# A change to a kernel

A Trainium2 kernel in raw Bass. Each change is traced through the code before it is run; then its result is given, and at the end why.

## The inputs

The reference program's inputs, by name, type and shape:

~~~text
x: float32 [4, 512, 512]
ctx_2048: float32 [4, 1601, 512]
L0_attn_Wi: float32 [512, 512]
L0_attn_Wf: float32 [512, 512]
L0_attn_Wg: float32 [512, 512]
L0_attn_Wo: float32 [512, 512]
L0_attn_gnorm_w: float32 [512]
L0_xattn_Wq: float32 [512, 512]
L0_xattn_Wk: float32 [512, 512]
L0_xattn_Wv: float32 [512, 512]
L0_ffn_w_ln1: float32 [512]
L0_ffn_wq: float32 [512, 512]
L0_ffn_bq: float32 [512]
L0_ffn_wk: float32 [512, 512]
L0_ffn_bk: float32 [512]
L0_ffn_wv: float32 [512, 512]
L0_ffn_bv: float32 [512]
L0_ffn_wo: float32 [512, 512]
L0_ffn_w_ln2: float32 [512]
L0_ffn_w_router: float32 [512, 8]
L0_ffn_w_gate_e: float32 [8, 512, 352]
L0_ffn_w_up_e: float32 [8, 512, 352]
L0_ffn_w_down_e: float32 [8, 352, 512]
L0_ffn_w_sh_gate: float32 [512, 1408]
L0_ffn_w_sh_up: float32 [512, 1408]
L0_ffn_w_sh_down: float32 [1408, 512]
L0_ffn_w_sh_eg: float32 [512, 1]
~~~

## The kernel

This version passes the check below. Parts that the changes do not touch are left out, as marked.

~~~python
import math
from contextlib import ExitStack
import numpy as np
import concourse.bass as bass
from concourse import mybir
F32 = mybir.dt.float32
F32R = mybir.dt.float32r
BF16 = mybir.dt.bfloat16
ALU = mybir.AluOpType
ACT = mybir.ActivationFunctionType
AX_X = mybir.AxisListType.X
P = 128
B, T, H = 4, 512, 512
KC = H // P
TT = T // P
N = 512
XH, XD = 32, 16
# ... lines 18 to 21 left out
HG = 4
NG = HH // HG
SPLIT_ROWS = 6 * XD
SH, SD = 16, 32
NEXP, MI, SI = 8, 352, 1408
# ... lines 27 to 30 left out
UNIT_BUFS = 4
class Count:
    def __init__(self, eng, sem, base=0):
        self.eng, self.sem, self.base, self.n = eng, sem, base, 0
# ... lines 35 to 54 left out
    def sem(self, *names):
        got = [self.nc.alloc_semaphore(self.tag + n) for n in names]
        self.sems += got
        return got if len(got) > 1 else got[0]
# ... lines 59 to 96 left out
class CrossStart:
    LOADED, SPLIT, MEANS, ROOTS = 4, 2, 3, 2
    def __init__(self, E):
        U = KC * H
# ... lines 101 to 104 left out
        self.raw = E.tile("c_unit", 14 * U, UNIT_BUFS, H)
        self.c_raw = E.tile("c_raw", 15 * U, self.LOADED, KC, P)
        self.ms, self.rr = (E.tile(f"c_roots{i}", 16 * U + i * UNIT_BUFS * XH, UNIT_BUFS, XH) for i in range(2))
class LayerNorm:
    STEPS = 3 * TT
# ... lines 110 to 139 left out
def hgrn(nc, X, ident, d):
    with ExitStack() as stack:
        m = Memory(nc, stack, "r_")
        U = KC * H
        E = Region(nc, m, "E", 16 * U + 2 * UNIT_BUFS * XH)
# ... lines 145 to 178 left out
        s_whi, s_wlo, s_x, s_xhi, s_xlo = m.sem("whi", "wlo", "x", "xhi", "xlo")
        s_gate, s_sig, s_v, s_free, s_o = m.sem("gate", "sig", "v", "free", "o")
        s_og, s_ohi, s_olo, s_acc = m.sem("og", "ohi", "olo", "acc")
        s_y, s_ss, s_z, s_ms, s_r, s_ve, s_rstd = m.sem("y", "ss", "z", "ms", "r", "ve", "rstd")
# ... lines 183 to 229 left out
        def _(pool):
# ... lines 231 to 233 left out
            def squares(n):
                b, t = divmod(n, KC)
                pool.wait_ge(s_o, n + 1)
                if n:
                    pool.wait_ge(s_acc, n)
                if t == 0:
                    pool.tensor_tensor(sumsq[:, 0, :], o[:, n % 2, :], o[:, n % 2, :], ALU.mult).then_inc(s_acc, 1)
                else:
                    own.done(pool.tensor_tensor(osq[:], o[:, n % 2, :], o[:, n % 2, :], ALU.mult))
                    own.wait()
                    if t == 1 and b:
                        pool.wait_ge(s_ss, b)
                    pool.tensor_tensor(sumsq[:, t % 2, :], sumsq[:, (t - 1) % 2, :], osq[:], ALU.add).then_inc(s_acc, 1)
# ... lines 247 to 457 left out
        def _(pe):
            pe.wait_ge(s_const, 2)
            keep_busy(pe, ss_bank, ident, 44)
            def gate(n, g):
                b, t = divmod(n, KC)
                ts = slice(t * P, (t + 1) * P)
                old = 3 * n + g - 5
# ... lines 465 to 539 left out
        self.kind, self.i, self.index, self.nth = kind, i, index, nth
        self.normalise = []
# ... lines 542 to 554 left out
        self.items, self.nths, self.of = [], {"X": TT}, {}
# ... lines 556 to 558 left out
        at = {p.index: p for p in self.items}
# ... lines 560 to 566 left out
        self.normalise = [[] for _ in self.fill]
# ... lines 568 to 571 left out
        nth = self.nths[kind] = self.nths.get(kind, 0) + 1
        self.items.append(Piece(kind, i, len(self.items), nth))
        self.of[kind, i] = self.items[-1]
# ... lines 575 to 683 left out
def cross_attention(nc, X, regions, first, begun, ident, d):
    line = Timeline()
# ... lines 686 to 689 left out
    CB, PB, RB, VB = 4, 3, 4, 6
# ... lines 691 to 698 left out
    with ExitStack() as stack:
        m = Memory(nc, stack, "c_")
        R, S, A, Q = regions
        sw_hi, sw_lo, h_hi, h_lo, qk_hi, qk_lo = first
        N = Region(nc, m, "N", 2 * UNIT_BUFS * XH)
# ... lines 704 to 712 left out
        c_raw, raw = begun.c_raw, begun.raw
        assert (CB, RB) == (begun.LOADED, UNIT_BUFS)
        at = PB * HG * T
# ... lines 716 to 731 left out
        ss = m.sb("ss", [P, TT])
# ... lines 733 to 735 left out
        rec = m.sb("rec", [P, TT * HG])
        on = sq[:, 0:TT * HG * XD].rearrange("p (q e) -> p q e", e=XD)
# ... lines 738 to 748 left out
        s_put, s_x, s_t, s_q, s_k, s_v = m.sem("put", "x", "t", "q", "k", "v")
# ... lines 750 to 757 left out
        s_ss, s_sms, s_srr, s_xs, s_hhi, s_hlo = m.sem("ss", "sms", "srr", "xs", "hhi", "hlo")
# ... lines 759 to 768 left out
        def _(sp):
# ... lines 770 to 800 left out
            def load_quad(q, first, last, s_done):
# ... lines 802 to 813 left out
                sp.dma_start(vq[:, buf, first:last].rearrange("p l h e -> p l (h e)"), vd[b, :, first:last, g * HG * VW:(g + 1) * HG * VW]).then_inc(s_done, 16)
# ... lines 815 to 830 left out
                    if (piece.kind, piece.i) == ("T", line.unit_of("KV", tile)):
# ... lines 832 to 835 left out
            for k in range(BLOCKS):
# ... lines 837 to 844 left out
                if k == line.ahead:
                    sp.wait_ge(s_put, last_turn.index + 1)
# ... lines 847 to 859 left out
        def _(pool):
# ... lines 861 to 865 left out
            def split(job):
                _, n = line.kind_of(job)
                pool.wait_ge(s_c[n % CB], 16 * (n // CB))
                pool.wait_ge(s_put, line.of[line.kind_of(job - 2)].index + 1)
# ... lines 870 to 882 left out
            for piece in line.items:
# ... lines 884 to 893 left out
                if piece is last_turn:
                    pool.wait_ge(s_put, last_products.index + 1)
# ... lines 896 to 917 left out
        def _(act):
            def high_part(n):
# ... lines 920 to 922 left out
                act.wait_ge(s_put, line.of[line.kind_of(job - 2)].index + 1)
                act.activation(c_hi[:, job % 2], c_raw[:, n % CB], ACT.Copy).then_inc(s_chi, 1)
# ... lines 925 to 927 left out
            for n in range(line.EARLY):
                if n == 4:
                    act.wait_ge(s_w, 16)
                    act.activation(w_hi[:, :, H:2 * H], w_raw[:], ACT.Copy).then_inc(s_whi, 1)
# ... lines 932 to 935 left out
                unit, src = line.unit_of("KV", n), bank_of(piece)
                act.wait_ge(s_put, piece.index + 1)
                if n % CT % 2 == 0 and unit >= RB:
                    act.wait_ge(s_put, turned_before(unit))
                act.activation(raw[:, unit % RB, n % CT % 2 * HD:n % CT % 2 * HD + HD], src[:, 0:HD], ACT.Copy).then_inc(s_k, 1)
                if v_stored(n):
                    act.wait_ge(s_vst[v_buf(n)], 16 * v_stored(n))
                act.activation(vt[:, v_buf(n), :, 0:XD], src[:, HD:H].rearrange("p (h e) -> p h e", e=XD), ACT.Copy).then_inc(s_v, 1)
# ... lines 944 to 950 left out
        def _(dve):
            own = Count(dve, s_own)
            heads = lambda ap: ap.rearrange("p (h e) -> p h e", e=XD)
            def mean_square(unit):
                w = width(unit)
                n = w // XD
                src = raw[:, unit % RB, 0:w]
# ... lines 958 to 964 left out
            def normalise(unit):
                w = width(unit)
                dve.wait_ge(s_r, unit + 1)
                src = heads(raw[:, unit % RB, 0:w])
                dve.tensor_tensor(src, src, rr[:, unit % RB, 0:w // XD].unsqueeze(2).to_broadcast([P, w // XD, XD]), ALU.mult).then_inc(s_kn, 1)
# ... lines 970 to 977 left out
            def take(piece, early, units):
                i, src = piece.i, bank_of(piece)
                if piece.kind != "KV" or not early:
                    dve.wait_ge(s_put, piece.index + 1)
                if piece.kind == "X":
                    job = line.job_of("Q", i)
                    chunks = src[:].rearrange("p (k t) -> p k t", k=KC)
                    if job >= 2:
                        dve.wait_ge(s_put, line.of[line.kind_of(job - 2)].index + 1)
                    own.done(dve.tensor_copy(c_hi[:, job % 2], chunks))
                    own.wait()
                    dve.tensor_tensor(c_lo[:, job % 2], chunks, c_hi[:, job % 2], ALU.subtract).then_inc(s_x, 1)
                if piece.kind == "Q" and i >= TT:
                    unit = line.unit_of("Q", i)
                    dve.wait_ge(s_put, turned_before(unit))
                    dve.tensor_copy(raw[:, unit % RB], src[:]).then_inc(s_q, 1)
                    dve.wait_ge(s_q, i + 1)
                if piece.kind == "KV" and not early:
                    unit = line.unit_of("KV", i)
                    if i % CT % 2 == 0:
                        dve.wait_ge(s_put, turned_before(unit))
                    at = i % CT % 2 * HD
                    dve.tensor_copy(raw[:, unit % RB, at:at + HD], src[:, 0:HD]).then_inc(s_k, 1)
                    if v_stored(i):
                        dve.wait_ge(s_vst[v_buf(i)], 16 * v_stored(i))
                    dve.tensor_copy(vt[:, v_buf(i), :, 0:XD], heads(src[:, HD:H])).then_inc(s_v, 1)
# ... lines 1004 to 1023 left out
                if piece.kind == "O":
# ... lines 1025 to 1028 left out
                    dve.tensor_tensor(on, src[:].rearrange("p (q e) -> p q e", e=32)[:, :, 0:XD],
                                      rec[:].unsqueeze(2).to_broadcast([P, TT * HG, XD]), ALU.mult).then_inc(s_o, 1)
# ... lines 1031 to 1034 left out
                if piece.kind == "H":
                    dve.wait_ge(s_small, 32)
                    dve.tensor_scalar(h_hi[:, i, :], src[:], w1[:, i:i + 1], None, ALU.mult).then_inc(s_hhi, 1)
                    dve.wait_ge(s_hhi, i + 1)
                    dve.scalar_tensor_tensor(h_lo[:, i, :], src[:], w1[:, i:i + 1], h_hi[:, i, :], ALU.mult, ALU.subtract).then_inc(s_hlo, 1)
                if piece.kind == "A" and i % line.QUARTERS == line.QUARTERS - 1:
# ... lines 1041 to 1045 left out
                    dve.tensor_scalar(qk[:, i], src[:], bqk[:, i, step:step + 1], None, ALU.add).then_inc(s_qb, 1)
# ... lines 1047 to 1065 left out
            def self_attention_ahead(j):
                if 0 <= j < TT:
                    own.done(dve.tensor_tensor(sq[:], X[:, j], X[:, j], ALU.mult))
                    own.wait()
                    dve.tensor_reduce(ss[:, j:j + 1], sq[:], AX_X, ALU.add).then_inc(s_ss, 1)
                    dve.wait_ge(s_ss, j + 1)
                if j == TT - 1:
                    dve.tensor_scalar(sms[:], ss[:], 1.0 / H, 1e-6, ALU.mult, ALU.add).then_inc(s_sms, 1)
# ... lines 1074 to 1080 left out
            dve.sem_inc(s_x, TT)
# ... lines 1082 to 1094 left out
            for k in range(BLOCKS + 3):
                if k < BLOCKS:
                    for t in line.sums[k]:
                        if t % CT == CT - 1:
                            q = t // CT
                            dve.wait_ge(s_pv, t + 1)
                            if q:
                                dve.wait_ge(s_put, line.of["O", q - 1].index + 1)
# ... lines 1103 to 1124 left out
        def _(pe):
            def emptied(piece):
# ... lines 1127 to 1134 left out
                else:
                    pe.wait_ge({"X": s_x, "Q": s_q, "T": s_t, "O": s_o}[piece.kind], piece.nth)
            def put(piece):
# ... lines 1138 to 1142 left out
                if piece.kind == "X":
                    if i >= (B - 1) * TT:
                        pe.wait_ge(s_norm, LayerNorm.STEPS)
                    for c in range(KC):
                        mm = pe.transpose(dst[:, c * P:(c + 1) * P], X[:, i, c * P:(c + 1) * P], ident[:])
                if piece.kind in ("Q", "KV"):
                    buf = line.job_of(piece.kind, i) % 2
                    lhs = (lambda c: c_hi[:, buf, c, :], lambda c: c_lo[:, buf, c, :])
                    if piece.kind == "Q":
                        pe.wait_ge(s_x, i + 1)
# ... lines 1153 to 1186 left out
                mm.then_inc(s_put, 1)
            def scores(u):
                t = u // 2
                q, kt = divmod(t, CT)
                if u % 2 == 0:
                    if q == 0 and kt in line.FIRST:
                        pe.wait_ge(s_first[line.FIRST.index(kt)], 16 * (HG + 1 + (HG // 2 if kt == 0 else 0)))
                    if q == 1 and kt in line.SECOND:
                        pe.wait_ge(s_second[line.SECOND.index(kt)], 16 * (HG + 1 + (HG // 2 if kt == 0 else 0)))
# ... lines 1196 to 1213 left out
            pe.sem_inc(s_put, TT)
# ... lines 1215 to 1230 left out
def first_step(regions):
    R, S, _, Q = regions
    w_hi = [R.tile(f"s_hi{i}", 2 * i * KC * H, KC, H, dt=F32R) for i in range(3)]
    w_lo = [R.tile(f"s_lo{i}", (2 * i + 1) * KC * H, KC, H, dt=F32R) for i in range(3)]
# ... lines 1235 to 1237 left out
def experts_input(regions):
    R, _, A, _ = regions
    hi = [R.tile(f"g_hi{b}", 2 * b * KC * T, KC, T, dt=F32R) for b in range(B - 1)] + [A.tile("g_hi", 0, KC, T, dt=F32R)]
    lo = [R.tile(f"g_lo{b}", (2 * b + 1) * KC * T, KC, T, dt=F32R) for b in range(B - 1)] + [A.tile("g_lo", KC * T, KC, T, dt=F32R)]
    return hi, lo
def experts_start(regions):
    S = regions[1]
    at = 2 * KC * MI
# ... lines 1246 to 1249 left out
class Item:
    def __init__(self, kind, n, i, index, nth, bank, old):
        self.kind, self.n, self.i, self.index, self.nth, self.bank, self.old = kind, n, i, index, nth, bank, old
HEADS_AT_ONCE = P // SD
ROUNDS = ((0,), (1, 3), (2,))
MAXIMA = ((3,), (2, 0), (1,))
NR = len(ROUNDS)
# ... lines 1257 to 1262 stand in the diff
        self.items, self.counts, self.spare, self.user = [], {}, 0, {}
        self.values = [self.item("V", 0, t) for t in VALUES[0:3]]
        self.turn = [self.item("T", 0, 0)]
        self.early, self.late = [], []
        for n in range(self.N):
            b, c = divmod(n, KC)
            self.early.append([])
            self.late.append([])
            for r in range(NR):
                early, late = [], []
                product = lambda kind, at, i: early.append(self.item(kind, at, i))
                if c == 0 and b and r == 1:
                    product("V", b, VALUES[2])
                if c == 3 and r == 1 and b + 1 < B:
                    product("V", b + 1, VALUES[0])
                if r < 2 and n + 2 < self.N:
                    product("A", n + 2, r)
                if c == 0 and r == 2:
# ... lines 1281 to 1294 stand in the diff
                if c == 1 and r == 2 and b:
# ... lines 1296 to 1304 stand in the diff
                self.late[n].append(late)
            if n + 1 < self.N:
                self.turn.append(self.item("T", n + 1, 0))
        self.ahead = [self.item("G", B - 2, k) for k in range(KC)]
        self.last = [self.item("O", B - 1, t) for t in range(TT)]
        self.behind = [self.item("G", B - 1, k) for k in range(KC)]
        self.end = [self.item(kind, n, 0) for kind, n in (("R", B - 2), ("L", B - 3), ("R", B - 1), ("L", B - 2), ("L", B - 1))]
        self.roots = [("H", 1), ("H", 2), ("O", 0), ("H", 3), ("O", 1), ("O", 2), ("O", 3)]
    def root(self, kind, b):
        return self.roots.index((kind, b))
    def item(self, kind, n, i):
        nth = self.counts[kind] = self.counts.get(kind, 0) + 1
        if kind == "G" and n >= B - 2:
            bank = i
        elif kind == "R" and n == B - 1:
            bank = HEADS_AT_ONCE
        else:
            bank = 6 + self.spare % 2
            self.spare += 1
        self.items.append(Item(kind, n, i, len(self.items), nth, bank, self.user.get(bank)))
        self.user[bank] = self.items[-1]
        return self.items[-1]
    def find(self, kind, n, i):
        return next(x for x in self.items if (x.kind, x.n, x.i) == (kind, n, i))
def self_attention(nc, X, regions, first, ahead, hx, slots, ident, ident16, d):
    HPC = P // SD
    SCALE = SD ** -0.5
    RING = KC + 2
    line = Steps()
    STEPS = line.N
    widths = (T, T, T - ROUNDS[2][0] * P)
    with ExitStack() as stack:
        m = Memory(nc, stack, "s_")
        R, S, A, Q = regions
        w_hi, w_lo, h_hi, h_lo, qk_hi, qk_lo = first
        U = Region(nc, m, "U", 8 * KC * MI)
# ... lines 1341 to 1344 left out
        x_in = [R.tile(f"s_in{i}", i * KC * H, TT, H) for i in (4, 5)]
# ... lines 1346 to 1355 left out
        pT = A.tile("s_pT", 0, 2, HPC, T)
        a_hi, a_lo = (A.tile(f"s_a{i}", (2 * HPC + i * RING) * T, RING, T, dt=F32R) for i in range(2))
        xs = A.tile("s_xs", (2 * HPC + 2 * RING) * T, TT, H)
        wo_raw = pT[:, 1]
        a = U.tile("s_a", AREA + FULL, T)
# ... lines 1361 to 1367 stand in the diff
        stats, mv = A.tile("s_stats", at, TT, 6), A.tile("s_mv", at + 32, TT, 2)
        ve, rstd = A.tile("s_ve", at + 48, TT), A.tile("s_rstd", at + 56, TT)
        psum, bank = m.banks()
        s_apart = m.sem("apart")
        s_bank, o_bank, sum_bank = bank[0:HPC], bank[4], bank[5]
        bank_of = lambda item: bank[item.bank]
        s_const, s_zero, s_ones, s_ld, s_filled = m.sem("const", "zero", "ones", "ld", "filled")
        s_hx = m.sem(*[f"hx{t}" for t in range(TT)])
        s_w = m.sem("w")
        s_whi, s_wlo = m.sem("whi", "wlo")
        s_xd, s_uphi, s_uplo = m.sem("xd", "uphi", "uplo")
# ... lines 1379 to 1389 stand in the diff
        def _(sp):
            sp.dma_start(wo_raw, d["wo"].rearrange("(k p) n -> p k n", p=P)).then_inc(s_w, 16)
            for dst, src in ((bqk[:], d["bqk"]), (sin, d["sin"].rearrange("p (a n) -> p a n", a=2)), (cos, d["cos"]), (w1[:], d["w1"]), (bv[:], d["bv"])):
                sp.dma_start(dst, src).then_inc(s_ld, 16)
# ... lines 1394 to 1396 left out
            for b in range(B):
                if b == 2:
                    sp.wait_ge(s_put, line.find("V", B - 1, VALUES[3]).index + 1)
# ... lines 1400 to 1403 left out
                    sp.wait_ge(s_put, line.find("A", STEPS - 1, 1).index + 1)
# ... lines 1405 to 1409 left out
                for t in range(TT):
                    if b == B - 1 and t >= 2:
                        sp.wait_ge(s_xd, t - 1)
                    else:
                        sp.wait_ge(s_xs, line.root("O", b) * TT + t + 1)
# ... lines 1415 to 1420 left out
        def _(pool):
# ... lines 1422 to 1425 left out
            def inverse_root(kind, b):
                u = line.root(kind, b)
                pool.wait_ge(s_ms, u + 1)
                if u:
                    pool.wait_ge(s_xs, u * TT)
                pool.tensor_tensor(rr, ms, half, ALU.pow).then_inc(s_r, 1)
# ... lines 1432 to 1442 left out
            pool.memset(half, -0.5).then_inc(s_const, 1)
            pool.wait_ge(s_const, 3)
            for n in range(2, STEPS):
                for i in range(2):
# ... lines 1447 to 1454 stand in the diff
                    pool.tensor_copy(qk_hi[:, n % 2, i], rot[:, i]).then_inc(s_hi, 1)
# ... lines 1456 to 1461 stand in the diff
            for b in (B - 2, B - 1):
                inverse_root("O", b)
        @block.scalar
        def _(act):
            def squares(kind, b, ts):
                u = line.root(kind, b)
                for t in ts:
                    if u or t:
                        act.wait_ge(s_ss, u * TT + t)
                    if u and t == 0:
                        act.wait_ge(s_ms, u)
                    if (kind, b) == ("H", B - 1):
                        act.wait_ge(s_norm, LayerNorm.STEPS)
# ... lines 1475 to 1481 stand in the diff
                apart(act, s_r, u + 1, s_apart)
                for t in ts:
                    if kind == "H" and b > 2:
                        act.wait_ge(s_hx[t], 16 * (b - 2))
                    src = X[:, b * TT + t] if kind == "H" else xs[:, t]
# ... lines 1487 to 1494 stand in the diff
                    if item.n == B - 2:
                        act.wait_ge(s_put, line.find("G", 1, KC - 1).index + 1)
                    if item.n == B - 1:
                        act.wait_ge(s_pv, STEPS * NR)
                    act.activation(g_hi[item.n][:, item.i, :], src, ACT.Copy, scale=w2[:, item.i:item.i + 1]).then_inc(s_ghi, 1)
                if item.kind == "H":
                    act.activation(h_hi[:, item.i, :], src, ACT.Copy, scale=w1[:, item.i:item.i + 1]).then_inc(s_hhi, 1)
                if item.kind == "A":
                    r = 2 * (item.n - 2) + item.i
                    if r >= 2:
                        act.wait_ge(s_tc, r - 1)
                        act.wait_ge(s_turned, r - 1)
                    c = item.n % KC
                    act.activation(qk[:, item.i], src, ACT.Identity, bias=bqk[:, item.i, c:c + 1]).then_inc(s_qb, 1)
                if item.kind == "V":
                    act.activation(v[:, item.i, :], src, ACT.Copy).then_inc(s_vs, 1)
                if item.kind == "T":
                    if item.n:
                        act.wait_ge(s_st, NR * item.n)
                    act.activation(negm[:], src, ACT.Copy, scale=-1.0).then_inc(s_ng, 1)
            def high_output(n):
                act.wait_ge(s_a, n + 1)
                if n >= RING:
                    act.wait_ge(s_put, line.find("O", (n - RING) // KC, TT - 1).index + 1)
                act.activation(a_hi[:, n % RING, :], a[:], ACT.Identity, bias=bv[:, n % KC:n % KC + 1]).then_inc(s_ahi, 1)
            for item in line.values[0:2]:
                take(item)
            act.wait_ge(s_w, 16)
            act.activation(w_hi[3], wo_raw, ACT.Copy).then_inc(s_whi, 1)
            take(line.values[2])
            take(line.turn[0])
            act.wait_ge(s_ld, 80)
            for n in range(STEPS):
                b, c = divmod(n, KC)
                if n == STEPS - 2:
                    act.wait_ge(s_ahead, 64)
                    act.activation(wr_hi, wr, ACT.Copy).then_inc(s_wrhi, 1)
                for r in range(NR):
                    act.wait_ge(s_st, n * NR + r + 1)
                    act.wait_ge(s_pv, n * NR + r)
                    act.activation(pT[:, 0, :, 0:widths[r]], psum[:, 0:HPC, 0:widths[r]], ACT.Exp, scale=SCALE).then_inc(s_ex, 1)
                    if n == 0 and r == 0:
                        act.wait_ge(s_wlo, 1)
                    if c == 1 and r < 2 and b + 1 < B:
# ... lines 1539 to 1558 stand in the diff
                ts = slice(t * P, (t + 1) * P)
                act.wait_ge(s_a, STEPS + t)
                act.activation(a_hi[:, (STEPS - 1) % RING, ts], a[:, ts], ACT.Identity, bias=bv[:, KC - 1:KC]).then_inc(s_ahi, 1)
                take(line.ahead[t])
            act.wait_ge(s_pv, STEPS * NR)
            act.wait_ge(s_tc, 2 * (STEPS - 2))
            act.wait_ge(s_sin, 2 * (STEPS - 2))
            for j in range(2):
                act.activation(up_hi[:, 0, j, :, 0:CHUNKS[0] * P], up_raw[:, j, :, 0:CHUNKS[0] * P], ACT.Copy).then_inc(s_uphi, 1)
            squares("O", B - 1, range(TT))
            normalise("O", B - 1, (0, 1))
            for item in line.behind:
                take(item)
        @block.vector
        def _(dve):
            def selectors():
                dve.memset(sel[:].bitcast(F32), 0.0).then_inc(s_zero, 1)
                dve.wait_ge(s_zero, 2)
                for j in range(HPC):
                    dve.memset(sel[SD * j:SD * j + 1, :].bitcast(F32), 1.0).then_inc(s_zero, 1)
            def mean(kind, b):
                u = line.root(kind, b)
                dve.wait_ge(s_ss, u * TT + TT)
                if u:
                    dve.wait_ge(s_r, u)
                dve.tensor_scalar(ms, ss, 1.0 / H, 1e-6, ALU.mult, ALU.add).then_inc(s_ms, 1)
            def take(item):
                src, r = bank_of(item), 2 * (item.n - 2) + item.i
                if item.kind == "H":
                    dve.wait_ge(s_hhi, item.nth)
                    dve.scalar_tensor_tensor(h_lo[:, item.i, :], src, w1[:, item.i:item.i + 1], h_hi[:, item.i, :], ALU.mult, ALU.subtract).then_inc(s_hlo, 1)
                if item.kind == "A":
                    if r >= 2:
                        dve.wait_ge(s_rot, r - 1)
                    apart(dve, s_qb, r + 1, s_apart)
                    dve.stream_shuffle(turned[item.i], qk[:, item.i], [(x + SD // 2) % SD for x in range(SD)]).then_inc(s_turned, 1)
                    dve.wait_ge(s_turned, r + 1)
                    swapped = turned[item.i].rearrange("p (a n) -> p a n", a=2)
# ... lines 1597 to 1603 stand in the diff
                        dve.wait_ge(s_put, line.find("H", item.n + 2, KC - 1).index + 1)
                    if item.n == B - 1:
                        dve.wait_ge(s_put, line.ahead[-1].index + 1)
                    if item.n:
                        dve.wait_ge(s_hx[item.i], 16 * item.n)
                    dve.tensor_tensor(xs[:, item.i], X[:, q], src, ALU.add).then_inc(s_x1, 1)
                    dve.wait_ge(s_x1, item.nth)
                    dve.scalar_tensor_tensor(X[:, q], X[:, q], 2.0, src, ALU.mult, ALU.add).then_inc(s_x, 1)
                if item.kind == "G":
                    dve.wait_ge(s_ghi, item.nth)
                    dve.scalar_tensor_tensor(g_lo[item.n][:, item.i, :], src, w2[:, item.i:item.i + 1], g_hi[item.n][:, item.i, :], ALU.mult, ALU.subtract).then_inc(s_glo, 1)
                if item.kind == "R":
                    dve.wait_ge(s_put, item.index + 1)
                    dve.wait_ge(s_rot, 2 * (STEPS - 2))
                    if item.n >= 2:
                        dve.wait_ge(s_put, line.find("L", item.n - 2, 0).index + 1)
                    dve.tensor_copy(turned[item.n % 2][0:LG, :], src[0:LG, :]).then_inc(s_lt, 1)
                if item.kind == "L":
                    dve.wait_ge(s_put, item.index + 1)
                    dve.tensor_copy(logit[:, item.n * TT:(item.n + 1) * TT, :], src[:, 0:TT * LG].rearrange("p (t n) -> p t n", t=TT)[:, :, 0:NEXP + 1]).then_inc(s_lc, 1)
            def maximum(n, r):
                dve.wait_ge(s_max, n * NR + r + 1)
                if n:
                    dve.wait_ge(s_put, line.turn[n - 1].index + 1)
                else:
                    dve.wait_ge(s_zero, 1)
                for at, t in zip((0, BESIDE), MAXIMA[r]):
                    dve.reduce_max(topx[:, t // 2, t % 2, ::SD], psum[:, 0:HPC, at:at + (t + 1) * P], AX_X).then_inc(s_top, 1)
            def low_output(n):
                dve.wait_ge(s_ahi, n + 1)
                dve.scalar_tensor_tensor(a_lo[:, n % RING, :], a[:], bv[:, n % KC:n % KC + 1], a_hi[:, n % RING, :], ALU.add, ALU.subtract).then_inc(s_alo, 1)
            norm = LayerNorm(dve, X, lambda t: (B - 1) * TT + t, (stats, mv, ve, rstd), Count(dve, s_norm), s_ve, s_rstd, s_apart, 0)
            dve.memset(topx, 0.0).then_inc(s_zero, 1)
            for r in range(NR):
                maximum(0, r)
# ... lines 1639 to 1645 left out
            for n in range(STEPS):
                b, c = divmod(n, KC)
                if n == STEPS - 2:
                    dve.wait_ge(s_wrhi, 1)
                    dve.tensor_tensor(wr_lo, wr, wr_hi, ALU.subtract).then_inc(s_wr, 1)
# ... lines 1651 to 1670 stand in the diff
                        for t in ts:
                            norm.statistics(t)
                        if r == NR - 1:
                            norm.variances()
                    if n == 3:
# ... lines 1676 to 1682 stand in the diff
                    dve.wait_ge(s_alo, n)
                if n < STEPS - 1:
                    dve.reciprocal(a[:], sum_bank).then_inc(s_rec, 1)
                    dve.wait_ge(s_rec, n + 1)
                    dve.tensor_tensor(a[:], o_bank, a[:], ALU.mult).then_inc(s_a, 1)
                for item in behind:
                    take(item)
            def last_low(t):
                ts = slice(t * P, (t + 1) * P)
                dve.wait_ge(s_ahi, STEPS + t)
                out = a_lo[:, (STEPS - 1) % RING, ts]
                dve.scalar_tensor_tensor(out, a[:, ts], bv[:, KC - 1:KC], a_hi[:, (STEPS - 1) % RING, ts], ALU.add, ALU.subtract).then_inc(s_alo, 1)
            for t in range(TT):
                ts = slice(t * P, (t + 1) * P)
                dve.reciprocal(a[:, ts], sum_bank[:, ts]).then_inc(s_rec, 1)
                dve.wait_ge(s_rec, STEPS + t)
                dve.tensor_tensor(a[:, ts], o_bank[:, ts], a[:, ts], ALU.mult).then_inc(s_a, 1)
# ... lines 1700 to 1705 left out
            for item in line.last[0:1] + line.ahead[0:2] + line.last[1:2] + line.ahead[2:4] + line.last[2:3]:
                take(item)
            dve.wait_ge(s_lo, 2 * (STEPS - 2))
            dve.wait_ge(s_st, STEPS * NR)
            dve.wait_ge(s_put, line.turn[-1].index + 1)
            low_weights(0)
            take(line.last[3])
            mean("O", B - 1)
            apart(dve, s_r, line.root("O", B - 1) + 1, s_apart)
# ... lines 1715 to 1718 left out
            for item in line.behind + [l1, r2, l2, r3, l3]:
                take(item)
        @block.tensor
        def _(pe):
            rows = [slice(SD * j, SD * j + SD) for j in range(HPC)]
# ... lines 1724 to 1730 stand in the diff
                k0, chunks = {None: (0, KC), 0: (0, KC - 1), 1: (KC - 1, 1)}[part]
                ends = {"first": part != 1, "last": part != 0}
                h = (lambda k: h_hi[:, k0 + k, :], lambda k: h_lo[:, k0 + k, :])
                if item.kind == "H":
                    pe.wait_ge(s_xs, line.root("H", n) * TT + TT)
# ... lines 1736 to 1747 left out
                if item.kind == "O":
                    pe.wait_ge(s_wlo, 1)
                    pe.wait_ge(s_alo, (n + 1) * KC + (i if n == B - 1 else 0))
# ... lines 1751 to 1753 left out
                if item.kind == "G":
                    if n < B - 2:
                        pe.wait_ge(s_in[n], 16)
                    else:
                        pe.wait_ge(s_xs, line.root("O", n) * TT + TT)
                    src = x_in[n] if n < B - 2 else xs
                    for t in range(TT):
                        mm = pe.transpose(dst[:, t * P:(t + 1) * P], src[:, t, i * P:(i + 1) * P], ident[:])
                if item.kind == "R":
# ... lines 1763 to 1767 left out
                if item.kind == "L":
# ... lines 1769 to 1775 left out
                if part != 0:
                    mm.then_inc(s_put, 1)
            def maxima(n, r):
# ... lines 1779 to 1782 left out
                for at, t in zip((0, BESIDE), ts):
                    L = (t + 1) * P
# ... lines 1785 to 1803 left out
            def weighted(n, r):
                c, b = n % KC, n // KC
                pe.wait_ge(s_ex, n * NR + r + 1)
                if r == 0 and n:
                    pe.wait_ge(s_a, n)
# ... lines 1809 to 1816 left out
                for at, kt in zip((0, BESIDE), ROUNDS[r]):
                    for j in range(HPC):
                        mm = pe.matmul(sum_bank[rows[j], kt * P:T], ones, pT[:, 0, j, at:at + T - kt * P], start=kt == 0, stop=True, skip_group_check=True)
# ... lines 1820 to 1822 left out
            for r in range(NR):
# ... lines 1824 to 1828 left out
            pe.wait_ge(s_zero, 2 + HPC)
            for n in range(STEPS):
                more = n + 1 < STEPS
                for r in range(NR):
# ... lines 1833 to 1837 left out
                    else:
                        pe.wait_ge(s_ex, n * NR + r)
                    scores(n, r)
                    early, late = line.early[n][r], line.late[n][r]
                    parted = early[-1] if more and r < 2 and early and not late and early[-1].kind in "AVO" else None
                    for item in early:
                        put(item, 0 if item is parted else None)
                    if more:
                        if r == 0 and n:
                            pe.wait_ge(s_hi, 2 * n)
                        pe.wait_ge(s_ex, n * NR + r + 1)
# ... lines 1849 to 1851 left out
                        put(parted, 1)
                    for item in late:
                        put(item)
                if more:
                    put(line.turn[n + 1])
# ... lines 1857 to 1863 stand in the diff
                else:
                    pe.wait_ge(s_xd, t - 1)
                for item in line.behind:
                    mm = pe.transpose(bank_of(item)[:, t * P:(t + 1) * P], xs[:, t, item.i * P:(item.i + 1) * P], ident[:])
                    if t == TT - 1:
                        mm.then_inc(s_put, 1)
            for item in line.end:
# ... lines 1871 to 1884 stand in the diff
ORDER = order_of_tiles()
first_half = lambda column: 2 * column if column < PAIRS else column + PAIRS
def unit_of(stage):
    if stage < len(CHUNKS):
        return stage
    return stage - len(CHUNKS) - NTILES if stage >= len(CHUNKS) + NTILES else None
class Pass:
    def __init__(self, p, stage, group=None, tile=None):
        self.p, self.stage, self.group, self.tile = p, stage, group, tile
        self.shared = tile is None
        self.subs = TT if self.shared else 1 + (ORDER[tile] < PAIRS)
# ... lines 1896 to 1900 left out
def schedule():
# ... lines 1902 to 1905 left out
    for tile in range(NTILES):
        out.append(Pass(len(out), units + tile, tile=tile))
# ... lines 1908 to 1910 left out
def moe(nc, X, regions, ahead, begun, hx, slots, ident, d, out):
    NR = NEXP + 1
    NI = len(IT)
    NTILE = B * TT
# ... lines 1915 to 1920 left out
    MIX = 2
# ... lines 1922 to 1931 left out
    with ExitStack() as stack:
        m = Memory(nc, stack, "m_")
        R, S, A, Q = regions
# ... lines 1935 to 1944 left out
        U = Region(nc, m, "U", 8 * KC * MI)
# ... lines 1946 to 1951 left out
        before = m.sb("before", [P, NEXP, NEXP])
# ... lines 1953 to 1966 left out
        upto, place = (S.tile(f"m_place{i}", at_s + i * NEXP * NTILE, NEXP * NTILE) for i in range(2))
# ... lines 1968 to 2003 left out
        s_gu, s_sig, s_t1, s_a, s_ahi, s_alo, s_y, s_x = m.sem("gu", "sig", "t1", "a", "ahi", "alo", "y", "x")
# ... lines 2005 to 2073 left out
        def _(pool):
# ... lines 2075 to 2079 left out
            pool.iota(count_i[:, 0:PAIRS], pattern=[[2, PAIRS]], base=0, channel_multiplier=0).then_inc(s_const, 1)
            pool.iota(count_i[:, PAIRS:NTILES], pattern=[[1, SINGLES]], base=2 * PAIRS, channel_multiplier=0).then_inc(s_const, 1)
# ... lines 2082 to 2137 left out
        def _(act):
            def split_up(w, j):
# ... lines 2140 to 2145 left out
                act.activation(up_hi[:, w % 2, j, :, 0:cols(w)], up_raw[:, j, :, 0:cols(w)], ACT.Copy).then_inc(s_uphi[j], 1)
            def split_down(w):
# ... lines 2148 to 2153 left out
                act.activation(dn_hi[:, 0:parts(w)], dn_raw[:, 0:parts(w)], ACT.Copy).then_inc(s_dnhi, 1)
# ... lines 2155 to 2172 left out
            for x in passes:
# ... lines 2174 to 2182 left out
                def high_act(i):
                    n, rows = base(p) + i, x.chunks[i][1]
                    act.wait_ge(s_a, n + 1)
                    if p >= 2:
                        act.wait_ge(s_y, ysub(p - 1))
                    act.activation(a_hi[0:rows, p % 2, i, 0:width], act_f[0:rows, 0:width], ACT.Copy).then_inc(s_ahi, 1)
                def high_turned():
                    act.wait_ge(s_turned, turned_before(p) + 1)
                    act.wait_ge(s_y, ysub(p - 1))
                    act.activation(a_hi[:, p % 2, :, 0:P], gu_bank[base(p) % 2][0][:, 0:NI * P].rearrange("p (i n) -> p i n", i=NI), ACT.Copy).then_inc(s_ahi, 1)
                def results():
                    for s in range(prev.subs):
# ... lines 2195 to 2198 left out
                        act.activation(ys[:, n % NY], y_bank[s], ACT.Copy).then_inc(s_ye, 1)
                fresh = first[w] == p and w + 1 < stages
                single = len(x.chunks) == 1
# ... lines 2202 to 2246 left out
        def _(dve):
# ... lines 2248 to 2255 left out
            def gated(x, i, half=None):
                n, rows, width = base(x.p) + i, x.chunks[i][1], x.across
                if half != 1:
                    dve.wait_ge(s_sig, n + 1)
                    if n:
                        dve.wait_ge(s_alo, n)
                        dve.wait_ge(s_ahi, n)
# ... lines 2263 to 2267 left out
                dve.tensor_tensor(act_f[0:rows, 0:width], act_f[0:rows, 0:width], gu_bank[n % 2][1][0:rows, 0:width], ALU.mult).then_inc(s_a, 1)
            def low_act(x, i):
                n, rows, width = base(x.p) + i, x.chunks[i][1], x.width
                dve.wait_ge(s_ahi, n + 1)
                dve.tensor_tensor(a_lo[0:rows, x.p % 2, i, 0:width], act_f[0:rows, 0:width], a_hi[0:rows, x.p % 2, i, 0:width], ALU.subtract).then_inc(s_alo, 1)
            def low_turned(x):
                n = base(x.p)
                dve.wait_ge(s_ahi, n + 1)
                dve.tensor_tensor(a_lo[:, x.p % 2, :, 0:P], gu_bank[n % 2][0][:, 0:NI * P].rearrange("p (i n) -> p i n", i=NI),
                                  a_hi[:, x.p % 2, :, 0:P], ALU.subtract).then_inc(s_alo, 1)
# ... lines 2278 to 2325 left out
            def places():
# ... lines 2327 to 2330 left out
                behind = few_f
# ... lines 2332 to 2411 left out
            for x in passes:
# ... lines 2413 to 2415 left out
                single = len(x.chunks) == 1
# ... lines 2417 to 2438 left out
                late = (p - S2 - 1) * MIX
# ... lines 2440 to 2579 left out
def program(nc, d, out, stop_after=9):
    with ExitStack() as stack:
# ... lines 2582 to 2584 left out
        X = m.sb("X", [P, B * TT, H])
# ... lines 2586 to 2633 left out
        at, out = 0, []
# ... lines 2635 to 2664 left out
~~~

## The check

Each version is built for the chip and then run in the instruction-level simulator with its race detector on. The run must end, and the outputs must be finite and agree with the reference within bounds. A version can fail by a data race, a semaphore race, a deadlock, NaN or inf, wrong values, a read of memory that it has not written, or a refusal by the build. The simulator fills memory that was never written with NaN and refuses most reads of bytes that still belong to an earlier tile. The race detector takes semaphore waits and drains, with what follows from them, as order. Queue order serves between TensorE's matmuls and transposes, except in the row-tile case below; on another engine it does not order a compute instruction's write after an earlier compute instruction's read, whatever the distance. It also counts as data races, when nothing orders them, two engines on one PSUM bank and 32-partition quadrant, reads included; two matmuls from different row tiles of one tiling mode into one bank and quadrant; and two Pool instructions in which different Q7 cores both read or both write the same 16 partitions, the cores being counted from each operand's start partition. A wait on an engine's compute instruction covers its earlier compute instructions. Most reads of SBUF or PSUM bytes last written under another tensor's name are refused, padding included.

## Change 1, to the kernel above

~~~diff
--- before.py
+++ after.py
@@ -1257,6 +1257,7 @@
 TOPS = (1, 3, 4)
 BESIDE = T - P
 VALUES = (0, 1, 3, 2)
+GATED = {(13, 1): ((0, 0),), (14, 0): ((0, 1), (0, 2)), (14, 1): ((0, 3), (1, 0)), (15, 0): ((1, 1), (1, 2))}
 class Steps:
     N = B * KC
     def __init__(self):
@@ -1281,14 +1282,9 @@
                     product("V", b, VALUES[3])
                 if c == 3 and r == 2 and b + 1 < B:
                     product("V", b + 1, VALUES[1])
-                if n == self.N - 1 and r == 0:
-                    product("R", 0, 0)
-                if n == self.N - 1 and r == 1:
-                    for k in range(KC):
-                        product("G", 1, k)
-                    product("L", 0, 0)
-                if n == self.N - 1 and r == 2:
-                    product("R", 1, 0)
+                if n == self.N - 1:
+                    for kind, b_of, k in ((("R", 0, 0),), (("G", 1, 3), ("R", 1, 0), ("L", 0, 0)), (("L", 1, 0),))[r]:
+                        product(kind, b_of, k)
                 if c == 1 and r == 2 and b + 1 < B:
                     for k in range(2, KC):
                         product("H", b + 1, k)
@@ -1296,9 +1292,8 @@
                     product("O", b - 1, 0)
                 if c == 2 and b:
                     product("O", b - 1, r + 1)
-                if n == self.N - 2 and r < 2:
-                    product("G", 0, 2 * r)
-                    late.append(self.item("G", 0, 2 * r + 1))
+                for at, g in GATED.get((n, r), ()):
+                    late.append(self.item("G", at, g))
                 if c == 1 and r == 1 and b + 1 < B:
                     late += [self.item("H", b + 1, k) for k in range(2)]
                 self.early[n].append(early)
@@ -1361,7 +1356,8 @@
         negm = U.tile("s_negm", 2 * AREA + 4 * T, T, dt=F32R)
         sel = m.sb("sel", [P, P], F32R)
         neg = m.sb("neg", [P, 2, P], BF16)
-        unused = pT[:, 1, :, T - P:T]
+        raw = [pT[:, 1, i] for i in (1, 2)]
+        unused = pT[:, 1, 3]
         ones = pT[:, 1, 0, 0:SD]
         half, ss, ms, rr = (pT[:, 1, 0, SD + i * TT:SD + (i + 1) * TT] for i in range(4))
         at = (2 * HPC + 2 * RING - 1) * T
@@ -1379,11 +1375,13 @@
         s_ss, s_ms, s_r, s_xs, s_put, s_hhi, s_hlo = m.sem("ss", "ms", "r", "xs", "put", "hhi", "hlo")
         s_vs, s_qb, s_tc, s_turned, s_sin, s_rot, s_hi, s_lo = m.sem("vs", "qb", "tc", "turned", "sin", "rot", "hi", "lo")
         s_max, s_top, s_ng, s_st, s_ex, s_pv = m.sem("max", "top", "ng", "st", "ex", "pv")
-        s_rec, s_a, s_ahi, s_alo, s_x1, s_x = m.sem("rec", "a", "ahi", "alo", "x1", "x")
+        s_rec, s_a, s_ahi, s_alo, s_taken, s_x1, s_x = m.sem("rec", "a", "ahi", "alo", "taken", "x1", "x")
         s_in, s_ahead, s_wrhi, s_wr = m.sem("in0", "in1"), m.sem("ahead"), m.sem("wrhi"), m.sem("wr")
         s_ghi, s_glo, s_lt, s_lc = m.sem("ghi", "glo", "lt", "lc")
         s_ve, s_rstd, s_norm = m.sem("ve", "rstd", "norm")
         emptied = {"H": s_hlo, "A": s_qb, "V": s_vs, "O": s_x, "T": s_ng, "G": s_glo, "R": s_lt, "L": s_lc}
+        copied = lambda item: item.kind == "O" and item.n < B - 1
+        signal = lambda item: s_taken if copied(item) else emptied[item.kind]
         m.clear_passed()
         block = stack.enter_context(nc.Block())
         @block.sync
@@ -1447,8 +1445,6 @@
                     rotate(n, i)
                 if n % KC == 2 and n // KC + 1 < B:
                     inverse_root("H", n // KC + 1)
-                if n % KC == 1 and n // KC >= 2:
-                    inverse_root("O", n // KC - 2)
                 pool.wait_ge(s_st, NR * (n - 1))
                 for i in range(2):
                     pool.wait_ge(s_rot, 2 * (n - 2) + i + 1)
@@ -1456,6 +1452,8 @@
                 for i in range(2):
                     pool.wait_ge(s_hi, 2 * (n - 2) + i + 1)
                     pool.tensor_tensor(qk_lo[:, n % 2, i], rot[:, i], qk_hi[:, n % 2, i], ALU.subtract).then_inc(s_lo, 1)
+                if n % KC == 1 and n // KC >= 2:
+                    inverse_root("O", n // KC - 2)
                 if n == 3:
                     pool.wait_ge(s_ve, 1)
                     pool.tensor_tensor(rstd, ve, half, ALU.pow).then_inc(s_rstd, 1)
@@ -1475,7 +1473,7 @@
                     if kind == "O":
                         act.wait_ge(s_x1, b * TT + t + 1)
                     src = X[:, b * TT + t] if kind == "H" else xs[:, t]
-                    act.activation(unused, src.rearrange("p (h n) -> p h n", h=HPC), ACT.Square, accum_out=ss[:, t:t + 1]).then_inc(s_ss, 1)
+                    act.activation(unused, src, ACT.Square, accum_out=ss[:, t:t + 1]).then_inc(s_ss, 1)
             def normalise(kind, b, ts):
                 u = line.root(kind, b)
                 act.wait_ge(s_ss, u * TT + TT)
@@ -1487,8 +1485,12 @@
                     act.activation(xs[:, t], src, ACT.Copy, scale=rr[:, t:t + 1]).then_inc(s_xs, 1)
             def take(item):
                 src = bank_of(item)
-                if item.kind in "HAVTG":
+                if item.kind in "HAVTG" or copied(item):
                     act.wait_ge(s_put, item.index + 1)
+                if copied(item):
+                    if item.nth > 2:
+                        act.wait_ge(s_x, item.nth - 2)
+                    act.activation(raw[item.nth % 2], src, ACT.Copy).then_inc(s_taken, 1)
                 if item.kind == "G":
                     if item.n == 0:
                         act.wait_ge(s_put, line.find("A", STEPS - 1, 1).index + 1)
@@ -1539,20 +1541,18 @@
                         normalise("H", b + 1, (2 * r, 2 * r + 1))
                     if r == 0 and n:
                         high_output(n - 1)
-                    if c == 0 and r == 0 and b >= 2:
-                        normalise("O", b - 2, (2, 3))
+                    if c == 2 and r == 1 and b:
+                        squares("O", b - 1, (0, 1))
+                    for item in line.early[n][r] + line.late[n][r]:
+                        take(item)
+                    if c == 0 and r < 2 and b >= 2:
+                        normalise("O", b - 2, (2 * r, 2 * r + 1))
                     if c == 0 and r < 2 and b + 1 < B:
                         squares("H", b + 1, (2 * r, 2 * r + 1))
-                    if c == 2 and r == 1 and b:
-                        squares("O", b - 1, (0, 1))
-                    if c == 3 and r == 0 and b:
+                    if c == 3 and b and r == (0 if n == STEPS - 1 else 1):
                         squares("O", b - 1, (2, 3))
-                    for item in line.early[n][r] + line.late[n][r]:
-                        take(item)
-                    if c == 3 and r == 2 and 0 < b < B - 1:
-                        normalise("O", b - 1, (0, 1))
-                    if n == STEPS - 1 and r:
-                        normalise("O", b - 1, (2 * r - 2, 2 * r - 1))
+                    if n == STEPS - 1 and r == 1:
+                        normalise("O", b - 1, range(TT))
                 if n + 1 < STEPS:
                     take(line.turn[n + 1])
             for t in range(TT):
@@ -1597,7 +1597,9 @@
                     dve.tensor_tensor(swapped, swapped, sin, ALU.mult).then_inc(s_sin, 1)
                 if item.kind == "O":
                     q = item.n * TT + item.i
-                    dve.wait_ge(s_put, item.index + 1)
+                    if copied(item):
+                        src = raw[item.nth % 2]
+                    dve.wait_ge(signal(item) if copied(item) else s_put, item.nth if copied(item) else item.index + 1)
                     if item.n == B - 1:
                         dve.wait_ge(s_norm, LayerNorm.STEPS)
                     if item.n + 2 < B:
@@ -1651,20 +1653,24 @@
                 behind = []
                 for r in range(NR):
                     items = line.early[n][r] + line.late[n][r]
+                    outputs = [x for x in items if x.kind == "O"]
+                    others = [x for x in items if x.kind != "O"]
                     if n == STEPS - 1 and r == 1:
                         mean("O", b - 1)
-                    if r == NR - 1 and n + 1 < STEPS:
-                        behind = [x for x in items if x.kind == "O"]
-                        for item in items:
+                    if r == NR - 1:
+                        for item in others:
                             if item.kind == "H":
                                 take(item)
+                        behind = outputs
+                    if n + 1 < STEPS:
                         maximum(n + 1, r)
-                    else:
-                        if n + 1 < STEPS:
-                            maximum(n + 1, r)
-                        if r == 0 and n:
-                            low_output(n - 1)
-                        for item in items:
+                    if r == 0 and n:
+                        low_output(n - 1)
+                    for item in others:
+                        if r < NR - 1 or item.kind != "H":
+                            take(item)
+                    if r < NR - 1:
+                        for item in outputs:
                             take(item)
                     ts = ((0, 1), (2,), (3,))[r]
                     if n == 1:
@@ -1676,7 +1682,7 @@
                         norm.scale(ts=ts)
                     if c == 0 and r == 2 and b + 1 < B:
                         mean("H", b + 1)
-                    if c == 3 and r == 1 and 0 < b < B - 1:
+                    if c == 3 and r == 2 and 0 < b < B - 1:
                         mean("O", b - 1)
                 dve.wait_ge(s_pv, NR * (n + 1))
                 if n:
@@ -1724,7 +1730,7 @@
             def put(item, part=None):
                 dst = bank_of(item)
                 if item.old and part != 1:
-                    pe.wait_ge(emptied[item.old.kind], item.old.nth)
+                    pe.wait_ge(signal(item.old), item.old.nth)
                 i, n = item.i, item.n
                 b, c = divmod(n, KC)
                 ts = slice(i * P, (i + 1) * P)
@@ -1857,7 +1863,7 @@
             for item in line.ahead + line.last:
                 put(item)
             for item in line.behind:
-                pe.wait_ge(emptied[item.old.kind], item.old.nth)
+                pe.wait_ge(signal(item.old), item.old.nth)
             for t in range(TT):
                 if t < 2:
                     pe.wait_ge(s_xs, line.root("O", B - 1) * TT + t + 1)
@@ -1871,14 +1877,14 @@
                 put(item)
     return U.offset, up_hi, up_lo
 TW = 256
-PAIRS, SINGLES = 17, 6
+PAIRS, SINGLES = 16, 7
 HALVES = 2 * PAIRS + SINGLES
 NTILES = PAIRS + SINGLES
 SLOTS = HALVES * P
 def order_of_tiles():
     out, pair = [], 0
     for single in range(SINGLES):
-        upto = min(3 * single + 3, PAIRS)
+        upto = (single + 1) * PAIRS // SINGLES
         out += [*range(pair, upto), PAIRS + single]
         pair = upto
     return out
~~~

### Trace

**1. Hunks, in order.**
- `GATED` spreads the eight `G` items of batches 0 and 1 over (13,1), (14,0), (14,1), (15,0). At n=15 the extra items become R0; G(1,3), R1, L0; then L1. Banks 6/7 and `s_put` indices shift.
- `raw` = `pT[:,1,1]` and `pT[:,1,2]`; `unused` becomes `pT[:,1,3]`.
- New `s_taken`, `copied`, `signal`.
- Pool: `inverse_root("O")` moves behind the qk splits.
- ACT: copies O to `raw`; `squares`/`normalise` of O move.
- DVE: O reads `raw`; take order and `mean("O")` change.
- PE: bank waits use `signal`.
- MoE: 16 pairs and 7 singles.

**2. Does the PE still put in index order?** In a round, all `product` calls precede the `GATED` loop. The c==1 late H items need `b + 1 < B`, so they never meet a gated round. The PE puts early, then late, then T, which is creation order. At (13,1) `late` is now nonempty, so `parted` is None and A(15,1) is put whole before G(0,0). Counts agree.

**3. Is L(1) now made twice?** Yes: (15,2) makes ("L", 1, 0), and `self.end` still holds ("L", B - 3) with B=4.
- `find("L", 1, 0)` returns the first, so R(3)'s wait names an index before the duplicate.
- R(3) also executes `dve.wait_ge(s_put, item.index + 1)` on itself, and its index follows the duplicate. The Trainium skill's TensorE page has matmuls completing in program order, so `turned[1]` is not overwritten under the duplicate's read.
- The duplicate rewrites the same logits. Its bank wait follows later DVE work, and `s_lc` and `nth` both count one more.

It is redundant work, with unchanged values on these lines.

**4. `raw` bytes.** `wo_raw = pT[:, 1]` held these first, under the same tile name. ACT waits `s_wlo` at n=0, r=0, before any O, so the last read of wo precedes it. O nth 1 and 2 write raw[1] and raw[0]; nth 3 waits `s_x` 1, and `s_x` sits on the second DVE read. A middle trip, nth 10, waits 8; the last, nth 12, waits 10. DVE waits `s_taken` >= nth. All twelve copied O items precede the four O(3), so the counts match. The slices are [P,512] fp32, PSUM to SBUF on ACT, which is legal.

**5. Bank release.** `pe.wait_ge(signal(item.old), item.old.nth)` waits for ACT's copy, and DVE now reads only `raw`. O(3) still uses `s_x`. No second reader of the bank remains.

**6. `unused`.** Source and output are both [P,512]. Consecutive squares wait on `s_ss`. g_lo[3] later covers `pT[:,1]`, but its DVE write waits `s_ghi`, an ACT instruction behind the last square and normalise. No new overlap.

**7. Can the `raw` loan deadlock?** At n=6, r=1, ACT squares O(0,0) and O(0,1) before taking nth 3. O(0,0) finishes at DVE's end of n=5; O(0,1) after DVE's (6,0) maximum, low output and A. Those need ACT's r=0 takes, already done. Then nth 3 needs `s_x` 1, also done. At (14,0) DVE takes G(0,1) and G(0,2) before O(2,1); ACT supplies O(2,1), G, G in r=0. The wait graph points backwards.

**8. Moved roots.** O(0) is u=2.
- Squares are at n=6 r=1 and n=7 r=1; the mean at n=7 r=2 waits `s_ss` 12.
- Pool iteration 9 waits `s_st` 24, scores through n=7, then computes the root.
- ACT normalises at n=8, r=0 and 1.
- H3 squares at n=8 wait `s_ms` 3. H3's mean waits `s_r` 3, and its root waits `s_xs` 12, reached in r=1. So `ss`, `ms` and `rr` are each held until read.
- O(1) repeats this at n=10 to 12.
- O(2): squares (2,3) at n=15 r=0, mean at r=1, root after Pool's loop, and normalise of four tiles at r=1. `s_xs` 20 is met by then.

**9. xs reuse.** O(1,0) at the end of n=9 waits `s_hx[0]` 16. Its store follows n=8's normalise, and H3's normalise at n=9 has its own `s_hx` wait. O(2) at n=13 needs the stores of n=12's normalise. Covered.

**10. Early G.** G(0,0) at (13,1): ACT waits for A(15,1), put just before, so q/k weights under g_hi[0] and g_hi[1] are finished. x_in waits for V(3,·) at n=12 r=2. The formerly passing ACT took G(1,·) before normalising O(2), so the x_in loads cannot wait on that root. R0 follows G(0,3); R1 follows G(1,3). At (15,0) G(1,2) waits on R0's `s_lt`; DVE reaches R0 after low_output(14), whose high half ACT wrote before its takes. No cycle.

**11. Who orders w2?** G scales by `w2[:, item.i:item.i + 1]`. `s_ld` 80 covers bqk, sin, cos, w1 and bv only. Formerly the first G stood behind `act.wait_ge(s_ahead, 64)` at n=14; G(0,0) now runs at n=13, ahead of that wait. If w2 is one of the four `s_ahead` loads, this reads it unordered. The line loading w2 is left out, so this stays open and is not counted as a proven fault.

**12. DVE order.** At r=2, H items come first, then the maximum; O goes to `behind`. At n=15 the non-O others R, G and L are taken exactly once and no O remains. Nothing is skipped.

**13. MoE tiles.** `upto` runs 2,4,6,9,11,13,16, so ORDER holds 16+7=23 tiles, as before. The iota starts and `first_half` follow the constants. Halves fall from 40 to 39. If eight experts share 4096 assignments, the ceilings sum to at most 39, and seven odd experts give exactly 16 pairs and 7 singles. The routing rule and the allocation are left out.

**14. Weighing.** The printed queues, banks and roots close. The riskiest new access is ACT's write to `raw`, closed by `act.wait_ge(s_x, item.nth - 2)` with DVE's `s_taken` wait. The w2 load before n=14 is the remaining doubt; if it fails, a data race is met first. The forecast is a pass.

Verdict before the run: it passes the check (chance of passing: 66 in 100).

### Result

The version failed with a data race.

~~~text
RaceCondition: Single-core race (core 0)
READ(S_w2_2042) without proper synchronization with prior op WRITE(S_w2_2042) that updates s_ahead to 32, but this READ only waited on s_ahead >= 0 since its last clear or decrement (16 increments before that are not counted). The prior op is SDMA packets on HWDGE queue of SP (qSPDynamicHW) engines 0,1,2,3,4,5,6,7,8,9,10,11,12,13,14,15 (#624 on engine 0).
Prior Instruction I-15591 :  SP DMACopy out=[dt.float32@S_w2_2042_set:[[4, 128], [1, 4]]] in=[dt.float32@in_w2_set:[[4, 128], [1, 4]]] queue=qSPDynamicHW mode=Copy oob_is_err=True cce_op=AluOpType.bypass single_packet=False ant_dge_precooked=True  update:S[s_ahead]+=16
Current Instruction I-16441 : ACT Activation wait:S[s_put]>=78 out=[dt.float32r@R_g_hi0_2029_set:[[2048, 128], [1, 512]]] in=[dt.float32@s_psum_set+3072:[[4096, 128], [1, 512]], 0, dt.float32@S_w2_2042_set:[[4, 128], [1, 1]], 0] func=ActivationFunctionType.Copy  update:S[s_ghi]++1
~~~

## Trying a fix

Step 11 left this open: `S_w2_2042` is `w2`, read as the scale of G(0,0). SP's load raises `s_ahead` to 32, while ACT's read carries only `s_put` >= 78 and its `s_ahead` order is 0. ACT needs all four loads, `s_ahead` 64, before batch 0's G activations; DVE follows through `s_ghi`.

~~~diff
--- before.py
+++ after.py
@@ -1495,4 +1495,5 @@
                     if item.n == 0:
                         act.wait_ge(s_put, line.find("A", STEPS - 1, 1).index + 1)
+                        act.wait_ge(s_ahead, 64)
                     if item.n == B - 2:
                         act.wait_ge(s_put, line.find("G", 1, KC - 1).index + 1)
~~~

The wait puts the complete `w2` load before ACT's first G read, and `s_ghi` carries that order to DVE. The loads' place in SP's queue is left out. They finished before n=14 in the passing version, so they likely stand behind nothing later than A(15,1). A deadlock follows if they need later work of n=13. The duplicate L(1) and the tile counts may still hide another fault, but their printed waits close. Chance of passing: 77 in 100.

The patched version passed the check.

The run confirms that ACT's wait for `s_ahead` 64 before batch 0's G items orders the `w2` read and brings no deadlock; the patched version was not run on a chip. It cures the fault and keeps every `GATED` placement. It gives up ACT passing n=13, round 1 before all four loads land. The forecast's placing of those loads rested on left-out lines. The other hunks were not tested alone.

## Why change 1 failed

A DMA's data counts as landed for a reader only behind a wait for the full count, as the Trainium skill's DMA page states. The message shows a read of `w2` with no `s_ahead` wait before it, while the load raises that semaphore to 32. The lines of the `s_ahead` loads are left out; the printed wait for 64, in steps of 16, points to four loads, and with several in flight on one semaphore only the full 64 shows that all have landed. Before the change, ACT's `act.wait_ge(s_ahead, 64)` under `if n == STEPS - 2` stood ahead of the first G, then made at n=14, round 0. `GATED` makes G(0,0) at n=13, round 1, so ACT reads `w2` before it reaches that wait. A chip could scale by stale `w2` if the load were late; not run.

The trace in hindsight. Step 11 reached the exact place: "G(0,0) now runs at n=13, ahead of that wait". It then left the question open because the load of `w2` is not printed, and step 14 weighed it as a lesser doubt and forecast a pass.

Elimination on printed lines was available. ACT's printed waits for DMAs up to n=13 are `s_w` 16, matched by the `wo` load; `s_ld` 80, matched by the five loads in SP's loop, none of them `w2`; and `s_hx`, which stands before writes to `xs`. The next is `s_ahead` 64 at n=14, exactly where the first `w2` reader used to stand. That fit makes `s_ahead` the likely guard, and the assumption needing proof was that something else covered `w2`.

Step 10 checked the early G for its destination, its `x_in` loads and cycles, but left its scale operand to step 11. Step 1 miscounted: `GATED` places seven G items, and the eighth, G(1,3), is a product at (15,1). That slip did not bear on the fault. In the patched version the duplicate L(1) of step 3 remains, and it passed.

To carry over. When a change moves the first reader of a loaded operand earlier on its queue, list every operand, scales included, and find a full-count DMA wait ahead of the new position, on that queue or on another engine whose later signal that queue waits for. If the only candidate wait now comes later, treat that as the leading suspicion.
